# A change to a kernel

A Trainium2 kernel in raw Bass. Each change is traced through the code before it is run; then its result is given, and at the end why.

## The inputs

The reference program's inputs, by name, type and shape:

~~~text
x: float32 [16, 64, 512]
ctx_4096: float32 [16, 64, 512]
pos_BxS2: int32 [16, 64]
mask_BxSxS2_ik0: int32 [16, 64, 64]
L0_xattn_Wq: float32 [64, 64]
L0_xattn_bq: float32 [64]
L0_xattn_Wk: float32 [64, 64]
L0_xattn_bk: float32 [64]
L0_xattn_Wv: float32 [64, 64]
L0_xattn_bv: float32 [64]
L0_xattn_Wo: float32 [64, 64]
L0_xattn_bo: float32 [64]
L0_ffn_gate_w: float32 [512, 8]
L0_ffn_expert_w: float32 [8, 512, 512]
L1_ffn_gate_w: float32 [512, 8]
L1_ffn_up_w: float32 [512, 1024]
L1_ffn_down_w: float32 [1024, 512]
L1_ffn_fc1_w: float32 [512, 256]
L1_ffn_fc2_w: float32 [256, 512]
L1_ffn_expert_w: float32 [256, 256]
L1_ffn_ln_gamma: float32 [512]
L1_ffn_ln_beta: float32 [512]
L2_xattn_Wq: float32 [512, 4096]
L2_xattn_Wk: float32 [512, 1024]
L2_xattn_Wv: float32 [512, 1024]
L2_xattn_Wo: float32 [4096, 512]
L2_ffn_weight: float32 [512, 512]
L2_ffn_bias: float32 [512]
L2_ffn_centroids: float32 [64, 512]
L2_ffn_assignments: int32 [512]
L3_xattn_Wq: float32 [512, 512]
L3_xattn_bq: float32 [512]
L3_xattn_Wk: float32 [512, 512]
L3_xattn_bk: float32 [512]
L3_xattn_Wv: float32 [512, 512]
L3_xattn_bv: float32 [512]
L3_xattn_interference: float32 [16, 4, 4]
L3_xattn_amp: float32 [1]
L3_xattn_Wo: float32 [512, 512]
L3_xattn_bo: float32 [512]
L3_ffn_c1_w: float32 [16, 512]
L3_ffn_c2_w: float32 [1792, 16]
L3_ffn_w1: float32 [1792, 512]
L3_ffn_w2t: float32 [1792, 512]
~~~

## The kernel

This version passes the check below. Parts that the changes do not touch are left out, as marked.

~~~python
from contextlib import ExitStack
import numpy as np
import concourse.bass as bass
from concourse import mybir
F32 = mybir.dt.float32
F32R = mybir.dt.float32r
I32 = mybir.dt.int32
U32 = mybir.dt.uint32
ALU = mybir.AluOpType
ACT = mybir.ActivationFunctionType
AX = mybir.AxisListType.X
P = 128
B, S, D = 16, 64, 512
# ... lines 14 to 16 left out
HALF = N // 2
EPS = 1e-5
NEG = -1e9
H0, WIN = 8, 16
HD0 = S // H0
PADL = WIN // 2
KW = D + WIN - 1
# ... lines 24 to 52 left out
    at, cols = {}, 0
    for name, a in parts.items():
        at[name] = (cols, cols + a.shape[1])
# ... lines 56 to 109 left out
X, XT, CT, C, CONST = 0, 4096, 8192, 12288, 16384
CONST_AT = constants()[1]
NCONST = (max(b for _, b in CONST_AT.values()) + 7) // 8 * 8
SMALL = CONST + NCONST
R = (SMALL + 1024 + 7) // 8 * 8
WORDS = 53200
STAT, MEAN, RSTD, HALVES, NBIAS, W0 = SMALL, SMALL + 48, SMALL + 64, SMALL + 72, SMALL + 80, SMALL + 96
# ... lines 117 to 121 left out
    def __init__(self, sem, base=0, total=None):
        self.sem, self.base, self.total = sem, base, total
# ... lines 124 to 126 left out
class Machine:
    def __init__(self, nc, ctx, dram, out):
        self.nc, self.ctx, self.dram, self.out = nc, ctx, dram, out
        self.at = (nc.sbuf_base + 31) // 32 * 32
        self.A = self.buf("arena", 0, R)
        self.plain, self.split, self.words = None, None, 0
        self.bank = ctx.enter_context(nc.psum_tensor("banks", [P, 8, 512], F32))
# ... lines 134 to 138 left out
    def sem(self, name, total=None):
        if self.fresh:
            self.fresh -= 1
            s = Sem(self.ctx.enter_context(self.nc.semaphore(name)), 0, total)
        else:
            old = self.spare.pop(0)
            s = Sem(old.sem, old.base + old.total, total)
        if total:
            self.spare.append(s)
        return s
    def buf(self, name, at, words, dtype=F32):
        assert at + words <= WORDS and at % 8 == 0
        return self.nc.alloc_sbuf_tensor_at(name, [P, words], dtype, offset=self.at + 4 * at)
    def use(self, name, words, split=0):
        self.words = words
        self.plain = self.buf(name, R, words)
        self.split = self.buf(name + "_split", R + words, split, F32R) if split else None
    def f(self, at, n, *shape):
        if at < R:
            t = self.A[:, at:at + n]
        elif at < R + self.words:
            t = self.plain[:, at - R:at - R + n]
        else:
            return self.r(at, n, *shape).bitcast(F32)
        return shaped(t, shape)
    def r(self, at, n, *shape):
        at -= R + self.words
        assert at >= 0
        return shaped(self.split[:, at:at + n], shape)
    def const(self, name):
        lo, hi = CONST_AT[name]
        return self.A[:, CONST + lo:CONST + hi]
    def load(self, sp, to, src, sem, part=P):
        sp.dma_start(self.f(to, src.shape[-1])[0:part, :], src).then_inc(sem.sem, 16)
    def own(self, v, ins):
        ins.then_inc(self.vector_self.sem, 1)
        self.vector_own += 1
        v.wait_ge(*self.vector_self(self.vector_own))
    def moments(self, v, norm, t):
        f = self.f
        self.own(v, v.bn_stats(f(STAT + 6 * t, 6), f(X + t * D, D)))
        ins = v.bn_aggr(f(MEAN + 2 * t, 2), f(STAT + 6 * t, 6))
        if t % 4 == 3:
            self.own(v, ins)
            var = f(MEAN + 2 * (t - 3), 8, 4, 2)[:, :, 1]
            v.tensor_scalar(f(RSTD + t - 3, 4), var, EPS, None, ALU.add).then_inc(self.var_done.sem, 1)
    def rsqrt(self, g, norm):
        if norm == 0:
            g.wait_ge(*self.half_set(1))
        for h in range(2):
            self.rsqrt_half(g, norm, h)
    def rsqrt_half(self, g, norm, h):
        f = self.f
        g.wait_ge(*self.var_done(2 * norm + h + 1))
        g.tensor_tensor(f(RSTD + 4 * h, 4), f(RSTD + 4 * h, 4), f(HALVES, 4), ALU.pow).then_inc(self.rstd_done.sem, 1)
    def scale(self, v, norm, xn):
        f = self.f
        for t in range(NT):
            if t % 4 == 0:
                v.wait_ge(*self.rstd_done(2 * norm + t // 4 + 1))
            v.tensor_scalar(f(xn + t * D, D), f(X + t * D, D), f(MEAN + 2 * t, 1), f(RSTD + t, 1), ALU.subtract,
                            ALU.mult).then_inc(self.xn_done.sem, 1)
def mm(pe, dst, lhsT, rhs, k=0, n=1):
    return pe.matmul(dst, lhsT=lhsT, rhs=rhs, start=(k == 0), stop=(k == n - 1))
def mm3(pe, dst, lhsT, rhs, k, n):
    for x, (i, j) in enumerate(((0, 0), (0, 1), (1, 0))):
        s = pe.matmul(dst, lhsT=lhsT[i], rhs=rhs[j], start=(k == 0 and x == 0), stop=(k == n - 1 and x == 2))
    return s
def stay_busy(m, pe, b, n):
    for _ in range(n):
        mm(pe, m.bank[:, b, 0:256], m.const("ident"), m.A[:, CONST:CONST + 256])
def turn4(m, pe, b, src):
    for c in range(DC):
        s = pe.transpose(m.bank[:, b, c * P:(c + 1) * P], src[:, c * P:(c + 1) * P], m.const("ident"))
    return s
def spread(t, count, step, n):
    return bass.AP(t.tensor, t.offset, [list(t.ap[0]), [step, count], [1, n]])
def attn0(m):
    f, A, bank, dram = m.f, m.A, m.bank, m.dram
    m.use("window", 2 * NT * KW + (1 + WIN) * D, 2 * WIN * D)
    K0, V0 = R, R + NT * KW
# ... lines 220 to 226 stand in the diff
    pads_set, proj_mm, proj_out = (m.sem(n, k) for n, k in (("pads_set", 5), ("proj_mm", 24), ("proj_out", 24)))
    prod_v, prod_g, dots_mm, dots_out, max_done = (
        m.sem(n, k) for n, k in (("prod_v", 48), ("prod_g", 48), ("dots_mm", 128), ("dots_out", 16), ("max", 16)))
# ... lines 230 to 236 stand in the diff
    TURN = (0, 2, 1, 4, 6, 3, 7, 5)
    PAIRS = ((0, 2), (1, 3), (4, 6), (5, 7))
    todo = ([("k", t) for t in range(NT)] + [("v", t) for t in range(4)] + [("q", t) for t in range(NT)]
            + [("v", t) for t in range(4, NT)])
    place, ring = {}, 0
    for what, t in todo:
        if what == "k" and t < 5:
            place[what, t] = t
        elif what == "q" and t in Q_BANK:
            place[what, t] = Q_BANK[t]
        else:
            place[what, t], ring = 5 + ring % 3, ring + 1
    cuts = [slice(c * P, (c + 1) * P) for c in range(4)]
    scale0 = HD0 ** -0.5
    bias0 = f(W0 + 4 * P, 4)
    dots = f(DOTS, WIN * D, WIN, D)
    hi, lo = m.r(ATT, WIN * D, WIN, D), m.r(ATT + WIN * D, WIN * D, WIN, D)
    def over_w(at, cut):
        return f(at, D)[:, cut].unsqueeze(1).broadcast_to([P, WIN, P])
    def sync(sp):
        m.load(sp, W0, dram["w0"], w0_in)
        for h in range(2):
            m.load(sp, C + h * 2048, dram["c"][:, h * 2048:(h + 1) * 2048], c_in[h])
        for h in range(2):
            m.load(sp, X + h * 2048, dram["x"][:, h * 2048:(h + 1) * 2048], x_in[h])
        m.load(sp, CONST, dram["const"], const_in)
    def tensor(pe):
        pe.wait_ge(*w0_in(16))
        for n, (what, t) in enumerate(todo):
            b = place[what, t]
            earlier = [i for i in range(n) if place[todo[i]] == b]
            if earlier:
                pe.wait_ge(*proj_out(earlier[-1] + 1))
            if what == "q":
                pe.wait_ge(*m.xn_done(t + 1))
            else:
                pe.wait_ge(*c_in[t // 4](16))
            mm(pe, bank[:, b, :], f(W0 + "qkv".index(what) * P, P),
               f((XT if what == "q" else C) + t * D, D)).then_inc(proj_mm.sem, 1)
        pe.wait_ge(*const_in(16))
        pe.wait_ge(*proj_out(24))
        at = CONST + CONST_AT["selw"][0] + P - 16
        begun = set()
        for w in range(WIN):
            if w >= 3:
                pe.wait_ge(*max_done(w - 2))
            for t in TURN:
                if t in ON_G:
                    pe.wait_ge(*prod_g(w * 3 + ON_G.index(t) + 1))
                else:
                    pe.wait_ge(*prod_v(w * 3 + [t in ts for ts in ON_V].index(True) + 1))
                sel = A[:, at - 16 * (t % 2):at - 16 * (t % 2) + 32]
                second = (w, t // 2) in begun
                begun.add((w, t // 2))
                pe.matmul(bank[t // 2 * 32:t // 2 * 32 + 32, 5 + w % 3, :], lhsT=sel, rhs=f(PROD + t * D, D),
                          start=not second, stop=second).then_inc(dots_mm.sem, 1)
        for c, cut in enumerate(cuts):
            pe.wait_ge(*exp_done(c + 1))
            for w in range(WIN):
                s = mm(pe, bank[:, c, 0:P], m.const("ident"), dots[:, w, cut], w, WIN)
            s.then_inc(sum_mm.sem, 1)
        stay_busy(m, pe, 7, 22)
# ... lines 299 to 311 stand in the diff
            if n >= 2:
                pe.wait_ge(*av_done(n - 1))
            for x, part in enumerate((hi, lo)):
                for i, t in enumerate(PAIRS[p]):
                    rows = slice(t // 2 * 32, t // 2 * 32 + 32)
# ... lines 317 to 326 stand in the diff
                v.wait_ge(*m.rstd_done(t // 4 + 1))
            v.tensor_scalar(f(XT + t * D, D), f(X + t * D, D), f(MEAN + 2 * t, 1), f(RSTD + t, 1), ALU.subtract,
                            ALU.mult).then_inc(m.xn_done.sem, 1)
        def top(w):
            v.wait_ge(*dots_out(w + 1))
            if w:
                v.wait_ge(*max_done(w))
            else:
                v.wait_ge(*pads_set(5))
            v.tensor_tensor(f(TOP, D), bank[:, 5 + w % 3, :], f(TOP, D), ALU.max).then_inc(max_done.sem, 1)
        v.wait_ge(*x_in[0](16))
        for t in range(4):
            m.moments(v, 0, t)
        v.wait_ge(*x_in[1](16))
        m.moments(v, 0, 4)
        for t in range(4):
            scale(t)
        for t in range(5, NT):
            m.moments(v, 0, t)
        for t in range(4, NT):
            scale(t)
        v.wait_ge(*pads_set(4))
        for w in range(WIN):
            for i, ts in enumerate(ON_V):
                t, n = ts[0], len(ts)
                if w == 0:
                    v.wait_ge(*proj_out(todo.index(("q", ts[-1])) + 1))
                else:
                    v.wait_ge(*dots_mm(NT * (w - 1) + TURN.index(ts[-1]) + 1))
                step = ts[-1] - t
                v.tensor_tensor(spread(f(PROD + t * D, D), n, step * D, D), bank[:, Q_BANK[t]:Q_BANK[t] + n, :],
                                spread(f(K0 + t * KW + w, D), n, step * KW, D), ALU.mult).then_inc(prod_v.sem, 1)
                if i == 1 and w:
                    top(w - 1)
        top(WIN - 1)
        v.wait_ge(*max_done(WIN))
        for cut in cuts:
            v.tensor_tensor(dots[:, :, cut], dots[:, :, cut], over_w(TOP, cut), ALU.subtract).then_inc(sub_done.sem, 1)
        def divide(c):
            v.wait_ge(*sum_mm(c + 1))
            v.reciprocal(f(SUM, D)[:, cuts[c]], bank[:, c, 0:P]).then_inc(sum_done.sem, 1)
            v.wait_ge(*sum_done(c + 1))
            v.tensor_tensor(dots[:, :, cuts[c]], dots[:, :, cuts[c]], over_w(SUM, cuts[c]), ALU.mult).then_inc(att_done.sem, 1)
        def low(c):
            v.wait_ge(*hi_done(c + 1))
            v.tensor_tensor(lo[:, :, cuts[c]], dots[:, :, cuts[c]], hi[:, :, cuts[c]].bitcast(F32),
                            ALU.subtract).then_inc(low_done.sem, 1)
        divide(0)
        for c in range(1, 4):
            divide(c)
# ... lines 377 to 383 stand in the diff
                                       ALU.add).then_inc(add_done.sem, 1)
            for i, t in enumerate(PAIRS[p]):
                v.wait_ge(*add_done(2 * p + i + 1))
                m.moments(v, 1, t)
# ... lines 388 to 398 stand in the diff
        g.memset(f(HALVES, NT), -0.5).then_inc(m.half_set.sem, 1)
        for at in (K0, V0):
            kv = f(at, NT * KW, NT, KW)
            g.memset(kv[:, :, 0:PADL], 0.0).then_inc(pads_set.sem, 1)
            g.memset(kv[:, :, PADL + D:KW], 0.0).then_inc(pads_set.sem, 1)
        g.memset(f(TOP, D), -3e38).then_inc(pads_set.sem, 1)
        m.rsqrt(g, 0)
        g.wait_ge(*pads_set(4))
        for w in range(WIN):
            for t in ON_G:
                if w == 0:
                    g.wait_ge(*proj_out(todo.index(("q", t)) + 1))
                else:
                    g.wait_ge(*dots_mm(NT * (w - 1) + TURN.index(t) + 1))
# ... lines 413 to 421 stand in the diff
    def scalar(act):
        act.wait_ge(*w0_in(16))
        for n, (what, t) in enumerate(todo):
            act.wait_ge(*proj_mm(n + 1))
            b = bank[:, place[what, t], :]
            if what == "q":
                to = b if t in Q_BANK else f(XT + t * D, D)
            else:
                to = f((K0 if what == "k" else V0) + t * KW + PADL, D)
            j = "qkv".index(what)
            act.activation(to, b, ACT.Identity, bias=bias0[:, j:j + 1]).then_inc(proj_out.sem, 1)
        for w in range(WIN):
            act.wait_ge(*dots_mm(NT * (w + 1)))
            act.activation(f(DOTS + w * D, D), bank[:, 5 + w % 3, :], ACT.Copy).then_inc(dots_out.sem, 1)
        act.activation(seltr[:, :], f(CONST + CONST_AT["selt"][0], NT * P), ACT.Copy).then_inc(selt_done.sem, 1)
        for c, cut in enumerate(cuts):
            act.wait_ge(*sub_done(c + 1))
            act.activation(dots[:, :, cut], dots[:, :, cut], ACT.Exp, scale=scale0).then_inc(exp_done.sem, 1)
        for c, cut in enumerate(cuts):
            act.wait_ge(*att_done(c + 1))
            act.activation(hi[:, :, cut], dots[:, :, cut], ACT.Copy).then_inc(hi_done.sem, 1)
    m.end = add_done(NT)
    return tensor, vector, scalar, pool, sync
def gate_rows(m, act, mm_sem, mm_at, out_sem, to):
    for h in range(2):
        act.wait_ge(*mm_sem(mm_at + h + 1))
        act.activation(m.f(to + h * HALF, HALF)[0:E0, :], m.bank[0:E0, 4 + h, :], ACT.Copy).then_inc(out_sem.sem, 1)
def gate_turn(m, pe, rows_done, turned, to):
    pe.wait_ge(*rows_done(2))
    for t in range(NT):
        s = pe.transpose(m.bank[:, 7, t * E0:(t + 1) * E0], m.f(to + t * P, P)[0:E0, :], m.const("ident")[0:E0, 0:E0])
    s.then_inc(turned.sem, 1)
def ffn0(m):
    f, r, A, bank, dram = m.f, m.r, m.A, m.bank, m.dram
    LOT = DC * D
    XN, WREP = R, R + 4096
    GATE = R + 4096 + 128
    LOG = GATE + 32
    TOP8, IDX, TMP = LOG + 64, LOG + 128, LOG + 192
    STAGED = R + 6144
    XTS = R + 12288
    EXS = XTS + 8192
    GS = EXS + 4096
    m.use("experts", 12288, 16384)
    gate_in, ct_in = m.sem("gate0_in"), m.sem("ct_in")
    expert_in = [m.sem(f"expert_in{j}") for j in range(3)]
    xlo = m.sem("ffn0_xlo", NT)
    ghi, glo, gate_mm, rows_done, gate_turned = (
        m.sem(f"ffn0_{n}", k) for n, k in (("ghi", 1), ("glo", 1), ("gate_mm", 2), ("rows", 2), ("gturned", 1)))
    gap_done, frac_done, wrep_done = m.sem("ffn0_gap", 1), m.sem("ffn0_frac", 1), m.sem("ffn0_wrep", 1)
    ehi, elo, expert_mm = (m.sem(f"ffn0_{n}", k) for n, k in (("ehi", E0), ("elo", E0), ("expert_mm", E0 * NT)))
    x_done = m.sem("ffn0_x")
    m.nmax_done, m.ke_done = m.sem("attn1_nmax", NT), m.sem("attn1_ke", NT)
    m.staged_free, m.products = elo(E0), expert_mm(E0 * NT)
    KE = XN
    start = m.end
    xs = [r(XTS + x * DC * N, DC * N, DC, N) for x in (0, 1)]
    m.ct_in = ct_in
    def es(e, c):
        return [r(EXS + e % 2 * 2 * LOT + x * LOT + c * D, D) for x in (0, 1)]
    def sync(sp):
        sp.wait_ge(*start)
        m.load(sp, GATE, dram["gate0"], gate_in)
        for e in range(3):
            m.load(sp, STAGED + e * LOT, dram["expert0"][:, e * LOT:(e + 1) * LOT], expert_in[e])
        m.load(sp, CT, dram["ct"], ct_in)
        for e in range(3, E0):
            sp.wait_ge(*elo(e - 2))
            m.load(sp, STAGED + e % 3 * LOT, dram["expert0"][:, e * LOT:(e + 1) * LOT], expert_in[e % 3])
    def tensor(pe):
        pe.wait_ge(*start)
        for t in range(NT):
            pe.wait_ge(*m.xn_done(8 + t + 1))
            if t >= 4:
                pe.wait_ge(*xlo(t - 3))
            turn4(m, pe, t % 4, f(XN + t * D, D)).then_inc(m.turned.sem, 1)
        pe.wait_ge(*xlo(NT))
        pe.wait_ge(*glo(1))
        for h in range(2):
            for c in range(DC):
# ... lines 502 to 505 left out
        for e in range(E0):
            pe.wait_ge(*elo(e + 1))
            for t in range(NT):
                if e:
                    pe.wait_ge(*x_done((e - 1) * NT + t + 1))
                elif t == 7:
# ... lines 512 to 515 left out
    def vector(v):
# ... lines 517 to 535 left out
        m.own(v, v.tensor_scalar(f(TMP + 8, NT), f(TMP, NT), 1.0, None, ALU.add))
# ... lines 537 to 545 left out
        v.tensor_tensor(f(WREP, 64, E0, NT), pick[0], pick[1], ALU.add).then_inc(wrep_done.sem, 1)
# ... lines 547 to 549 left out
        for e in range(E0):
            for t in range(NT):
                v.wait_ge(*expert_mm(e * NT + t + 1))
                x = f(X + t * D, D)
                v.scalar_tensor_tensor(x, bank[:, t, :], f(WREP + e * NT + t, 1), x, ALU.mult, ALU.add).then_inc(x_done.sem, 1)
# ... lines 555 to 597 left out
GATEH, GATEL, LOG1, TOP1, RW1, NMAX1, KSUM1 = (W0 + x for x in (0, 32, 64, 128, 192, 200, 208))
def attn1(m):
    f, A, bank, dram = m.f, m.A, m.bank, m.dram
# ... lines 601 to 620 left out
    wide_mm, q_done, o_mm, x_done = (m.sem(f"attn1_{n}", NT) for n in ("wide_mm", "q", "o_mm", "x"))
# ... lines 622 to 627 left out
    def tensor(pe):
# ... lines 629 to 637 left out
        for t in range(NT):
# ... lines 639 to 642 left out
            for c in range(DC):
                s = mm(pe, bank[:, 2 + t % 2, 0:P], f(KET + c * N + t * P, P), f(CT + c * N + t * P, P), c, DC)
            s.then_inc(kv_mm.sem, 1)
        for t in range(NT):
            at = CONST + CONST_AT["selw"][0] + P - 16 - 16 * (t % 2)
            pe.wait_ge(*xe_done(t + 1))
            s = mm(pe, bank[t // 2 * 32:t // 2 * 32 + 32, 4, :], A[:, at:at + 32], f(XN + t * D, D), t % 2, 2)
        s.then_inc(sums_mm.sem, 1)
        pe.wait_ge(*lat_in(16))
        for j in range(NL):
            for k in range(NL):
                s = mm(pe, bank[:, 6 + j, :], f(EXT + k * LAT1 + j * P, P), f(FC2 + k * D, D), k, NL)
            s.then_inc(prod_mm.sem, 1)
        pe.wait_ge(*rsum_done(1))
        def widen(t):
# ... lines 658 to 660 left out
            mm(pe, bank[:, t % 2, :], A[:, at:at + P], f(KE, D)).then_inc(wide_mm.sem, 1)
        def mix(c, k):
            if k == 0 and c >= 2:
                pe.wait_ge(*mix_out(c - 1))
            s = mm(pe, bank[:, 5 - c % 2, :], f(FC1T + k * D + c * P, P), f(PROD1 + k * D, D), k, NL)
# ... lines 666 to 670 left out
        for t in range(NT):
# ... lines 672 to 676 left out
            mm(pe, bank[:, 6 + t % 2, :], f(KV + t * P, P), f(XN + t * D, D)).then_inc(o_mm.sem, 1)
            mix(t // NL, t % NL)
    def vector(v):
# ... lines 680 to 690 left out
        def query(t):
            v.wait_ge(*wide_mm(t + 1))
# ... lines 693 to 695 left out
        for t in range(NT):
# ... lines 697 to 700 left out
            v.tensor_tensor(x, bank[:, 6 + t % 2, :], x, ALU.add).then_inc(x_done.sem, 1)
# ... lines 702 to 718 left out
        for hi, at, done in ((ups[0], UP, up_hi), (downs[0], DOWN, down_hi)):
# ... lines 720 to 751 left out
def ffn1(m):
    f, bank, dram = m.f, m.bank, m.dram
# ... lines 754 to 758 left out
    SQ, BETA = (W0 + 256, R + 33280), C + 3584
# ... lines 760 to 856 left out
    def vector(v):
# ... lines 858 to 887 left out
        v.tensor_tensor(f(RW, NT), top[:, :, 0], top[:, :, 1], ALU.add).then_inc(rw_done.sem, 1)
        for n in range(1, NU1):
            square(n)
        def total(t):
# ... lines 892 to 894 left out
            v.tensor_tensor(y, bank[:, t % 4, :], y, ALU.add).then_inc(ln_var.sem, 1)
# ... lines 896 to 898 left out
            v.tensor_scalar(f(RSTD + t, 1), f(MEAN + 2 * t + 1, 1), EPS, None, ALU.add).then_inc(ln_var.sem, 1)
# ... lines 900 to 902 left out
        def final(t):
# ... lines 904 to 906 left out
            v.tensor_tensor(x, y_of(t), x, ALU.add).then_inc(x_done.sem, 1)
            v.wait_ge(*x_done(t + 1))
            m.moments(v, 4, t)
        def positions():
# ... lines 911 to 913 left out
            m.own(v, v.tensor_tensor(pos, pos, wrap, ALU.add))
# ... lines 915 to 919 left out
            m.own(v, v.tensor_scalar(keep, fill, -1.0, 1.0, ALU.mult, ALU.add))
# ... lines 921 to 978 left out
    def pool(g):
# ... lines 980 to 983 left out
        def beta(t):
            x = f(X + t * D, D)
            g.tensor_tensor(x, x, f(BETA, D), ALU.add).then_inc(beta_done.sem, 1)
# ... lines 987 to 1025 left out
def attn2(m):
    f, r, bank, dram, nc = m.f, m.r, m.bank, m.dram, m.nc
    STG_Q, STG_O, STG_KV = R, R + 2048, R + 4096
    QT, SC = XT, C + 2048
# ... lines 1030 to 1032 left out
    KT = CONST + CONST_AT["selt"][0]
# ... lines 1034 to 1039 left out
    NB = 4
# ... lines 1041 to 1067 left out
    def group_load(sp, g, lo, hi, to, sem):
        sp.dma_start(f(to, hi - lo), dram["attn2"][g, :, lo:hi]).then_inc(sem.sem, 16)
# ... lines 1070 to 1085 left out
    def tensor(pe):
# ... lines 1087 to 1093 left out
        def take(u):
            if u not in at_ring and u[0] == "k":
                pe.wait_ge(*score_read(2 * u[1] - 1 + u[2]))
            elif u not in at_ring:
                pe.wait_ge(*turn_out(4 * u[1] - 3 + u[2]))
            elif at_ring[u] >= NB:
                old = ring[at_ring[u] - NB]
                if old[0] == "v":
                    pe.wait_ge(*bank_a(2 * old[1] + old[2] + 1))
                else:
                    vector_has(pe, old)
            return bank[:, place(u), :]
        def k_rows(g, h):
            to = take(("k", g, h, 0))
            for c in range(DC):
                s = mm(pe, to, f(STG_KV + g % 2 * 1024 + c * D2, D2), f(CT + c * N + h * HALF, HALF), c, DC)
            s.then_inc(use_mm.sem, 1)
        def q_rows(g, q, h, between=None, pieces=False):
            to = take(("q", g, q, h))
            for c in range(DC):
                if pieces and c % 2 == 0:
                    pe.wait_ge(*wq_lo(2 * g - 1 + c // 2))
                s = mm3(pe, to, [w[:, c * QH2 * D2 + q * D2:][:, 0:D2] for w in wqs],
# ... lines 1117 to 1121 left out
        def v_rows(g, h):
            to = take(("v", g, h, 0))
            for t in range(4):
                for c in range(DC):
                    s = mm(pe, to[:, t * P:(t + 1) * P], f(CT + c * N + (4 * h + t) * P, P),
                           f(STG_KV + g % 2 * 1024 + DC * D2 + c * D2, D2), c, DC)
            s.then_inc(use_mm.sem, 1)
        def score(h, c):
            for bb, hp in [(bb, hp) for bb in range(8) for hp in range(2)][4 * c:4 * c + 4]:
                at = (bb // 2 * 4 + hp * 2 + bb % 2) * 64
                s = mm(pe, bank[:, 4 + at // 512, at % 512:at % 512 + 64],
# ... lines 1133 to 1148 left out
        def apply(g, h):
            for k in range(2):
# ... lines 1151 to 1153 left out
                for bp in (2 * k, 2 * k + 1):
                    for b2, to in enumerate(pair):
                        rows = slice(b2 * 64, b2 * 64 + 64)
                        s = mm(pe, to[:, (bp % 2) * 256:(bp % 2 + 1) * 256], vn[rows, (4 * h + bp) * P:(4 * h + bp + 1) * P],
# ... lines 1158 to 1160 left out
        def output(g, t, h):
            vector_has(pe, ("a", g, h, 1 if t < 2 else 3))
            to = take(("o", g, t, h))
            for q in range(QH2):
                s = mm3(pe, to, [x[:, q, t * P:(t + 1) * P] for x in ats], [w[:, q * D:(q + 1) * D] for w in wos], q, QH2)
# ... lines 1166 to 1224 left out
    def vector(v):
# ... lines 1226 to 1240 left out
        def rotary_add(u):
            i, h = at_turn[u], u[2] if u[0] == "k" else u[3]
            rot, qc = f(ROT + i % 2 * HALF, HALF), f(QC + i % 2 * HALF, HALF)
            if u[0] == "k":
                to = f(KT + h * HALF, HALF)
            else:
                to = f(QT + h * QH2 * HALF, QH2 * HALF, 8, QH2, S)[:, :, u[2], :]
# ... lines 1248 to 1250 left out
            v.tensor_tensor(to, qc, rot, ALU.add).then_inc(rot_add.sem, 1)
# ... lines 1252 to 1254 left out
        def softmax_top(g, h):
# ... lines 1256 to 1263 left out
            m.own(v, v.tensor_tensor(s4, s4, mn, ALU.add))
            m.own(v, v.tensor_reduce(top, rows, axis=AX, op=ALU.max))
            v.tensor_tensor(rows, rows, top.unsqueeze(2).broadcast_to([P, 16, 64]), ALU.subtract).then_inc(sub_done.sem, 1)
        def softmax_sum(g, h):
            rows, tot = f(SC + h * 1024, 1024, 16, 64), f(SOFT + 32 * h + 16, 16)
            v.wait_ge(*exp_done(2 * g + h + 1))
            m.own(v, v.tensor_reduce(tot, rows, axis=AX, op=ALU.add))
# ... lines 1271 to 1280 left out
        def output_add(g, t, h):
# ... lines 1282 to 1284 left out
            v.tensor_tensor(x, bank[:, place(u), :], x, ALU.add).then_inc(bank_v.sem, 1)
# ... lines 1286 to 1328 left out
    def scalar(act):
# ... lines 1330 to 1332 left out
        for j, to in ((0, COS), (1, SIN)):
            for h in range(2):
                act.wait_ge(*rope_mm(2 * j + h + 1))
                act.activation(to[:, h * HALF:(h + 1) * HALF], bank[:, 4 + 2 * j + h, :], ACT.Copy).then_inc(rope_out.sem, 1)
# ... lines 1337 to 1440 left out
C1S, C1H = W0, W0 + 384
MIX, SI, BVB = R + 11296, R + 8736, R + 6144
def ffn2(m):
    f, bank, dram = m.f, m.bank, m.dram
# ... lines 1445 to 1465 left out
    def tensor(pe):
# ... lines 1467 to 1476 left out
        for t in range(NT):
            for c in range(DC):
                s = mm(pe, bank[:, 7, t * NCL:(t + 1) * NCL], f(XT + c * N + t * P, P), f(CENT + c * NCL, NCL), c, DC)
        s.then_inc(dots_mm.sem, 1)
        def dense(t):
            if t >= 4:
                pe.wait_ge(*y_done(t - 3))
            for c in range(DC):
                s = mm(pe, bank[:, t % 4, :], f(XT + c * N + t * P, P), f(WT + c * D, D), c, DC)
# ... lines 1486 to 1489 left out
        for t in range(NT):
            s = mm(pe, bank[0:NCL, 6, 0:1], f(DT + t * NCL, NCL), f(ONES, 1), t, NT)
# ... lines 1492 to 1495 left out
        mm(pe, bank[:, 5, :], f(QSEL + 32, P)[0:NCL, :], f(AHOT, D)[0:NCL, :]).then_inc(rsel_mm.sem, 1)
        for t in range(3, NT):
            dense(t)
    def vector(v):
# ... lines 1500 to 1505 left out
        m.own(v, v.tensor_tensor(f(ASG, D), f(ASG, D), f(AHOT, D), ALU.add))
# ... lines 1507 to 1510 left out
        for T in range(DC):
# ... lines 1512 to 1515 left out
            v.tensor_tensor(mix, mix, m.const("ident"), ALU.add)
# ... lines 1517 to 1525 left out
        m.own(v, v.tensor_reduce(top8, dt, axis=AX, op=ALU.add))
# ... lines 1527 to 1535 left out
        def with_bias(t):
# ... lines 1537 to 1539 left out
            v.tensor_tensor(f(YS[t % 2], D), bank[:, t % 4, :], f(CENT + DC * NCL, D), ALU.add).then_inc(y_done.sem, 1)
        with_bias(0)
        for t in range(NT):
# ... lines 1543 to 1546 left out
            v.scalar_tensor_tensor(x, f(YS[t % 2], D), f(QSEL + t, 1), x, ALU.mult, ALU.add).then_inc(x_done.sem, 1)
# ... lines 1548 to 1571 left out
def attn3(m):
    f, A, bank, dram = m.f, m.A, m.bank, m.dram
    BQK, BKM, BVS = R + 8760, R + 8768, R + 6656
    FW = {"k": R + 24576, "q": R + 26624, "v": R + 28672}
    KX, QT, VN, OT, XN = R + 12288, R + 16384, C, R + 20480, R + 20480
    VX, PT, VD, W1 = R + 26624, R + 8832, R, R
    ONE, INV, KRAW = W0 + 768, R + 10880, R + 11296
# ... lines 1579 to 1612 left out
    def tensor(pe):
# ... lines 1614 to 1618 left out
        for i, w in enumerate("vkq"):
            for c in range(DC):
# ... lines 1621 to 1623 left out
                for T in range(DC):
                    to, mix = bank[:, 4 + n % 4, T * P:(T + 1) * P], f(MIX + T * P, P)
                    if w == "v":
                        to, mix = to.rearrange("p (h m d) -> p h m d", h=4, m=M3), by_state(MIX + T * P)
                    s = mm(pe, to, f(W3 + "qkv".index(w) * 2048 + T * D + c * P, P), mix)
                s.then_inc(fold_mm.sem, 1)
        pe.wait_ge(*fold_out(12))
        for j in range(8):
            mm(pe, bank[:, 6, j:j + 1], f(MIX + j % DC * P, P), f(SM3 + j, 1))
        for T in range(DC):
            s = mm(pe, bank[:, 7, T * P:(T + 1) * P].rearrange("p (h m d) -> p h m d", h=4, m=M3),
# ... lines 1635 to 1637 left out
        for t in range(NT):
            if t >= 6:
                pe.wait_ge(*bias_out(2))
            for c in range(DC):
                s = mm(pe, bank[:, t, :], f(CT + c * N + t * P, P), f(FW["v"] + c * D, D), c, DC)
            s.then_inc(vn_mm.sem, 1)
        def k_rows(T, h, b, chunks):
            for c in chunks:
                s = mm(pe, bank[:, b, :], f(FW["k"] + c * D + T * P, P), f(CT + c * N + h * HALF, HALF), c, DC)
            if chunks[-1] == DC - 1:
                s.then_inc(k_mm.sem, 1)
        def q_rows(i):
# ... lines 1650 to 1652 left out
            for c in range(DC):
                s = mm(pe, bank[:, 4 + i % 4, :], f(FW["q"] + c * D + T * P, P), f(XT + c * N + h * HALF, HALF), c, DC)
# ... lines 1655 to 1666 left out
        def score(j):
# ... lines 1668 to 1674 left out
            for p in range(2):
                for b2 in range(2):
                    b = 4 * u + 2 * p + b2
                    for h in range(4):
                        rows = slice(32 * h, 32 * h + 32)
                        s = mm(pe, bank[b2 * S:(b2 + 1) * S, h, p * 256:(p + 1) * 256], f(QT + T * N + b * S, S)[rows, :],
# ... lines 1681 to 1692 left out
        def times_v(j):
# ... lines 1694 to 1702 left out
            for p in range(2):
                for b2 in range(2):
                    b = 4 * u + 2 * p + b2
                    for a in range(2):
                        for h in range(4):
                            mm(pe, bank[32 * h:32 * h + 32, 6, (2 * p + b2) * S:(2 * p + b2 + 1) * S],
                               f(VX + (b * 2 + a) * P + 32 * h, 32), f(PT + (h * 4 + p * 2 + a) * P + b2 * S, S), a, 2)
            for p in range(2):
                for a in range(2):
                    for h in range(4):
                        s = mm(pe, bank[32 * h:32 * h + 32, 6, 256 + p * P:256 + (p + 1) * P], f(ONE + 32 * a, 32),
# ... lines 1714 to 1725 left out
        for j in range(NU):
# ... lines 1727 to 1734 left out
            if n < 2 * DC:
# ... lines 1736 to 1738 left out
                elif j % 2:
# ... lines 1740 to 1744 left out
    def vector(v):
# ... lines 1746 to 1750 left out
        for t in range(NT):
            v.wait_ge(*vn_mm(t + 1))
            v.tensor_tensor(f(VN + t * D, D), bank[:, t, :], f(BVS, D), ALU.add).then_inc(vn_out.sem, 1)
# ... lines 1754 to 1836 left out
    def pool(g):
        g.memset(f(ONE, 64), 0.0).then_inc(zero_set.sem, 1)
        for t in range(NT):
            x = f(X + t * D, D)
            g.wait_ge(*m.xn_done(40 + t + 1))
            g.tensor_tensor(x, x, f(SM3 + 29, D), ALU.add).then_inc(bo_done.sem, 1)
# ... lines 1843 to 1854 left out
        def keys(T, h):
            g.wait_ge(*k_raw(2 * T + h - 1))
            g.wait_ge(*score_mm(UN * (T - 1) + 2 * h + 2))
            for k in range(M3):
                s = g.tensor_scalar(f(KX + h * 2048, 2048, 8, M3, S)[:, :, k, :], f(KRAW, HALF, 8, S),
                                    m.const("is_m")[:, k:k + 1], f(BKM + T * M3 + k, 1), ALU.mult, ALU.add)
# ... lines 1861 to 1867 left out
def ffn3(m):
    f, bank, dram = m.f, m.bank, m.dram
# ... lines 1870 to 1887 left out
    hturned, ht_hi, ht_lo, out_mm, x_done = (m.sem(f"ffn3_{n}") for n in ("hturned", "ht_hi", "ht_lo", "out_mm", "x"))
# ... lines 1889 to 1898 left out
    def tensor(pe):
        pe.wait_ge(*m.wo3_in(16))
        def project(t):
# ... lines 1902 to 1904 left out
            for c in range(DC):
                s = mm(pe, bank[:, t % 4, :], f(OT + c * N + t * P, P), f(WO3 + c * D, D), c, DC)
# ... lines 1907 to 1920 left out
        def inter(u):
# ... lines 1922 to 1924 left out
            mm(pe, bank[:, u % 2, 0:wd], low[0:96, t * P:(t + 1) * P], c2s[0:96, j * D:j * D + wd]).then_inc(inter_mm.sem, 1)
# ... lines 1926 to 1933 left out
        def out(w):
# ... lines 1935 to 1938 left out
            elif j == 0 and t:
# ... lines 1940 to 1945 left out
            s.then_inc(out_mm.sem, 1)
# ... lines 1947 to 1981 left out
    def vector(v):
        v.wait_ge(*c1_hi(1))
        v.tensor_tensor(c1s[1][:, :], f(C1S, DC * 96), c1s[0][:, :].bitcast(F32), ALU.subtract).then_inc(c1_lo.sem, 1)
        def add_wo(t):
# ... lines 1986 to 1988 left out
            v.tensor_tensor(x, bank[:, t % 4, :], x, ALU.add).then_inc(wo_add.sem, 1)
# ... lines 1990 to 2042 left out
        def h_low(w):
# ... lines 2044 to 2046 left out
            if w >= 2:
                v.wait_ge(*out_mm(w - 1))
# ... lines 2049 to 2057 left out
        for u in range(2, NU + 2):
# ... lines 2059 to 2065 left out
            if units[u - 2][1] == 3:
                t = units[u - 2][0]
                x = f(X + t * D, D)
                v.wait_ge(*out_mm(u - 1))
                v.tensor_tensor(x, bank[:, 6 + t % 2, :], x, ALU.add).then_inc(x_done.sem, 1)
    def scalar(act):
# ... lines 2072 to 2107 left out
        for w in range(NU):
# ... lines 2109 to 2111 left out
            if w >= 2:
                act.wait_ge(*out_mm(w - 1))
# ... lines 2114 to 2168 left out
~~~

## The check

Each version is built for the chip and then run in the instruction-level simulator with its race detector on. The run must end, and the outputs must be finite and agree with the reference within bounds. A version can fail by a data race, a semaphore race, a deadlock, NaN or inf, wrong values, a read of memory that it has not written, or a refusal by the build. The simulator fills memory that was never written with NaN and refuses most reads of bytes that still belong to an earlier tile.

## Change 1, to the kernel above

~~~diff
--- before.py
+++ after.py
@@ -220,7 +220,10 @@
     TOP, PROD = V0 + NT * KW, CT
     DOTS = TOP + D
     ATT = DOTS + WIN * D
-    AV, SLOTS, SUM = DOTS, 8, PROD + 2048
+    SLOTS, SUM = [DOTS + j * 2 * D for j in range(8)] + [K0 + j * 2 * D for j in range(4)], PROD + 2048
+    NS, NQ = len(SLOTS), WIN // 4
+    def four_done(q):
+        return fours[q % 3](16 * (q // 3 + 1))
     seltr = m.buf("selt_split", CT, NT * P, F32R)
     w0_in, const_in = m.sem("w0_in", 16), m.sem("const_in", 16)
     x_in, c_in = [m.sem(f"x_in{h}", 16) for h in range(2)], [m.sem(f"c_in{h}", 16) for h in range(2)]
@@ -230,7 +233,8 @@
     sub_done, exp_done, sum_mm, sum_done, att_done, hi_done, low_done = (
         m.sem(n, 4) for n in ("sub", "exp0", "sum_mm", "sum_done", "att", "att_hi", "att_low"))
     selt_done, wide_mm, av_done, pair_done, out_mm = (
-        m.sem(n, k) for n, k in (("selt_done", 1), ("wide_mm", 64), ("av_done", 64), ("pair_done", 32), ("out0_mm", 32)))
+        m.sem(n, k) for n, k in (("selt_done", 1), ("wide_mm", 64), ("av_done", 64), ("pair_done", 32), ("out0_mm", 16)))
+    fours = [m.sem(f"four_done{i}") for i in range(3)]
     add_done = m.sem("add0_done", NT)
     ON_V, ON_G = ((0, 2), (4, 6), (7,)), (1, 3, 5)
     Q_BANK = {0: 0, 2: 1, 4: 2, 6: 3, 7: 4}
@@ -299,13 +303,12 @@
         pe.wait_ge(*selt_done(1))
         pe.wait_ge(*low_done(4))
         def to_out(k):
-            p = k // 8
-            pe.wait_ge(*pair_done(k + 1))
-            if k % 8 == 0 and p >= 2:
+            p = k // NQ
+            pe.wait_ge(*four_done(k))
+            if k % NQ == 0 and p >= 2:
                 pe.wait_ge(*add_done(2 * (p - 1)))
             for i in range(2):
-                s = mm(pe, bank[:, 4 + p % 2 * 2 + i, :], f(W0 + 3 * P, P), f(AV + (2 * k % SLOTS * 2 + i) * D, D),
-                       k % 8, 8)
+                s = mm(pe, bank[:, 4 + p % 2 * 2 + i, :], f(W0 + 3 * P, P), f(SLOTS[4 * k % NS] + i * D, D), k % NQ, NQ)
             s.then_inc(out_mm.sem, 1)
         for n in range(4 * WIN):
             p, w = n // WIN, n % WIN
@@ -317,10 +320,10 @@
                     s = pe.matmul(bank[:, n % 2 * 2 + i, :], lhsT=seltr[rows, t * P:(t + 1) * P], rhs=part[rows, w, :],
                                   start=x == 0, stop=x == 1)
             s.then_inc(wide_mm.sem, 1)
-            if n % 2 and n >= 5:
-                to_out((n - 5) // 2)
-        to_out(30)
-        to_out(31)
+            if n % 4 == 1 and n >= 9:
+                to_out((n - 9) // 4)
+        to_out(14)
+        to_out(15)
     def vector(v):
         def scale(t):
             if t % 4 == 0:
@@ -377,7 +380,7 @@
             low(c - 1)
         low(3)
         def add(p):
-            v.wait_ge(*out_mm(8 * (p + 1)))
+            v.wait_ge(*out_mm(NQ * (p + 1)))
             for i, t in enumerate(PAIRS[p]):
                 x = f(X + t * D, D)
                 v.scalar_tensor_tensor(x, bank[:, 4 + p % 2 * 2 + i, :], bias0[:, 3:4], x, ALU.add,
@@ -388,11 +391,17 @@
         for n in range(4 * WIN):
             p, w = n // WIN, n % WIN
             v.wait_ge(*wide_mm(n + 1))
-            if n >= SLOTS:
-                v.wait_ge(*out_mm((n - SLOTS) // 2 + 1))
-            v.tensor_tensor(f(AV + n % SLOTS * 2 * D, 2 * D, 2, D), bank[:, n % 2 * 2:n % 2 * 2 + 2, :],
+            if n >= NS:
+                old = n - NS
+                if old % 4 == 0:
+                    v.wait_ge(*out_mm(old // 4 + 1))
+                elif old % 4 == 2:
+                    v.wait_ge(*four_done(old // 4))
+                else:
+                    v.wait_ge(*pair_done(old // 2 + 1))
+            v.tensor_tensor(f(SLOTS[n % NS], 2 * D, 2, D), bank[:, n % 2 * 2:n % 2 * 2 + 2, :],
                             spread(f(V0 + PAIRS[p][0] * KW + w, D), 2, 2 * KW, D), ALU.mult).then_inc(av_done.sem, 1)
-            if w == 7 and p:
+            if w == 11 and p:
                 add(p - 1)
         add(3)
     def pool(g):
@@ -413,9 +422,12 @@
                 g.tensor_tensor(f(PROD + t * D, D), f(XT + t * D, D), f(K0 + t * KW + w, D),
                                 ALU.mult).then_inc(prod_g.sem, 1)
         for k in range(2 * WIN):
-            at = AV + 2 * k % SLOTS * 2 * D
+            to, other = (f(SLOTS[(2 * k + x) % NS], 2 * D) for x in (0, 1))
             g.wait_ge(*av_done(2 * k + 2))
-            g.tensor_tensor(f(at, 2 * D), f(at, 2 * D), f(at + 2 * D, 2 * D), ALU.add).then_inc(pair_done.sem, 1)
+            g.tensor_tensor(to, to, other, ALU.add).then_inc(pair_done.sem, 1)
+            if k % 2:
+                g.wait_ge(*pair_done(k + 1))
+                g.dma_start(f(SLOTS[(2 * k - 2) % NS], 2 * D), to, accum_op=ALU.add).then_inc(fours[k // 2 % 3].sem, 16)
             if k == 27:
                 m.rsqrt_half(g, 1, 0)
         m.rsqrt_half(g, 1, 1)
~~~

### Trace

1. The hunks in order.
- Hunk 1 replaces `AV, SLOTS = DOTS, 8` by a list of 12 addresses (8 in DOTS, 4 in K0). It adds `NS`, `NQ` and `four_done`.
- Hunk 2 cuts the `out0_mm` total from 32 to 16 and adds three `fours` semaphores.
- Hunk 3 makes PE `to_out` run once per four products, into banks 4 to 7, reading `SLOTS[4*k % NS]`.
- Hunk 4 moves the PE call points: `n % 4 == 1 and n >= 9`, then 14 and 15.
- Hunk 5 makes `add` wait on `out_mm(NQ*(p+1))`.
- Hunk 6 gives vector products new slot waits and moves `add` to `w == 11`.
- Hunk 7 has Pool add pairs and, for odd k, issue an accumulating DMA on `fours`.

2. Addresses. KW = 527, so K0 = R to R+4216, V0 = R+4216 to R+8432, TOP = R+8432, DOTS = R+8944 and ATT = R+17136. `m.use` gives 2·8·527 + 17·512 = 17136 plain words. Slots 0 to 7 cover DOTS to R+17136, exactly the end of plain. Slots 8 to 11 cover R to R+4096, below V0. Every `f(SLOTS[..], 2*D)` stays in plain, and no space is added.

3. May slots 8 to 11 be written when n = 8 arrives? K0 is read by vector and Pool in the dot products. Vector's `top(WIN - 1)` waits `dots_out(16)`. Act gave that after `dots_mm(128)`, and PE gave the last of those after `prod_g(48)` and `prod_v(48)`. All K0 readers are therefore complete before the softmax, and the products come later. Act's K projections precede those reads.

4. May slots 0 to 7 be written over `dots`? PE's sums are awaited by `divide` through `sum_mm`, act's high part by `low` through `hi_done`, and vector's own low reads by PE's `low_done(4)` before `wide_mm`, on which each product waits. That area is free.

5. Pool by hand. k = 0: waits `av_done(2)`, slot 0 += slot 1. k = 1: waits `av_done(4)`, slot 2 += slot 3, waits `pair_done(2)`, and the DMA adds slot 2 into slot 0 on `fours[0]`. k = 13: slot 26 % 12 = 2 += slot 3, and the DMA goes into slot 24 % 12 = 0 on `fours[6 % 3]` = `fours[0]`. k = 31: slot 62 % 12 = 2, DMA into slot 60 % 12 = 0, on `fours[15 % 3]` = `fours[0]`. NS is even, so a pair never wraps apart. The wait on `pair_done(k + 1)` covers both the destination (pair k−1) and the source (pair k), including stragglers among the Q7 cores.

6. Is the DMA legal? It is issued from GpSimd, fp32 to fp32, SBUF to SBUF. The Trainium skill's page on DMA ties accumulation to SWDGE, which this is, and speaks of accumulating destinations in SBUF. A row is 1024 elements, under the stated CCE limit of 2048. Each element is named once. The same page warns that another DMA's write to the destination bytes during an accumulate is lost. The next users of the destination are PE, which waits `four_done(k)`, and the vector rewrite, taken next.

7. Slot reuse, first trip. n = 12 (old 0) waits `out_mm(1)`, so PE has read the sum in slot 0. n = 13 (old 1) waits `pair_done(1)`, covering Pool's read of slot 1. n = 14 (old 2) waits `four_done(0)`, covering the DMA's read of slot 2. n = 15 (old 3) waits `pair_done(2)`. A middle trip, n = 34: old 22, 22 % 4 = 2, `four_done(5)` = `fours[2](32)`; slot 22 % 12 = 10 is the source of DMA q = 5 (k = 11, slot 22 % 12). Last, n = 63: old 51, `pair_done(26)`, and pair 25 reads slots 50 and 51. Each reader of each slot kind has a wait.

8. Can `fours` be met early by another DMA's increments? DMA q and q+3 share a semaphore, and the skill warns about two in flight on one. DMA 3 is issued after `av_done(16)`. That needs product 12, hence `out_mm(1)`, hence PE's finished `four_done(0)`; and product 14, hence vector's own `four_done(0)`. At most one DMA per semaphore is in flight, and both waits on 16 are over before 32 is approached. q = 15 counts `fours[0]` to 96 = 16·(5+1), matching `four_done(15)`.

9. PE order. `to_out(0)` falls at n = 9 and needs products 0 to 3. At n = 13 `to_out(1)` needs products to 7. At n = 61 it is `to_out(13)`, then 14 and 15: sixteen increments, equal to the new total. Could PE and vector block each other? Product 12 needs `out_mm(1)`, issued after wide 9, while wide 9 needs only `av_done(8)`. Wide 13 needs `av_done(12)`, that is products 0 to 11. Product 60 needs `out_mm(13)`, from `to_out(12)` at n = 57. After the loop products 62 and 63 need `four_done(12)` and `pair_done(26)`, both earlier. No cycle appears.

10. The `add` positions. `add(p-1)` at n = 16p+11 needs `out_mm(4p)`, whose last comes at PE n = 16p+5; vector at that n already has `wide_mm(16p+12)`. PE's bank reuse: k = 8 waits `add_done(2)` (add(0), vector n = 27) while PE is at n = 41; k = 12 waits `add_done(4)` (add(1), n = 43) at n = 57. Both are met. Groups of four with `k % NQ, NQ` start at the first matmul and alternate bank pairs 4,5 and 6,7, so no accumulation is broken and vector reads a pair PE is not writing.

11. Pool at k = 27 runs `rsqrt_half(g, 1, 0)` after `av_done(56)`. The variance for tiles 0 to 3 appears after `add(1)` at n = 43, before product 55. The second half waits on `add(3)`, which needs DMA 15, already issued. No block.

12. What follows in `ffn0`? XN = R now overlies the K0 slots, and GATE at R+4224 is above them. The printed loads wait `start` = `add_done(8)`, which implies `out_mm(16)`, hence every four and PE read. Vector writes of XN come after its own `add(3)`. The writers in lines left out of `ffn0` cannot be checked.

13. Semaphore supply: three more without totals shift the recycling in `sem`. The value of `fresh` is in lines left out, so neither exhaustion nor a shifted reuse can be argued from the print. `four_done` uses the Sem call, which carries the base.

14. Values: the sum per quad is (p0+p1)+(p2+p3) in fp32, then four matmuls accumulate 16 windows. Only the association changes, so the sums agree within rounding.

15. Weighing: the riskiest access is the accumulating DMA into a slot that PE then reads and vector rewrites. `pe.wait_ge(*four_done(k))` and the three-way wait on `old` close it. No fault follows from the printed lines; the residual risk is the shifted semaphore recycling and the builder's handling of `accum_op`. The forecast is that the version should pass.

Verdict before the run: it passes the check (chance of passing: 84 in 100).

### Result

The version passed the check.

## Why change 1 passed

A near version failed with a semaphore race:

~~~text
SemaphoreRace: Pool (I-1508) increments semaphore 133:four_done from 16 to 32 and is not ordered after PE (I-530)'s wait for it >= 16, which can be met by Pool (I-1502) (incremented it to 16) and also by this update: on hardware the wait may pass after either.
~~~

From that version to this one:

~~~diff
--- before.py
+++ after.py
@@ -223,4 +223,6 @@
     SLOTS, SUM = [DOTS + j * 2 * D for j in range(8)] + [K0 + j * 2 * D for j in range(4)], PROD + 2048
     NS, NQ = len(SLOTS), WIN // 4
+    def four_done(q):
+        return fours[q % 3](16 * (q // 3 + 1))
     seltr = m.buf("selt_split", CT, NT * P, F32R)
     w0_in, const_in = m.sem("w0_in", 16), m.sem("const_in", 16)
@@ -233,5 +235,5 @@
     selt_done, wide_mm, av_done, pair_done, out_mm = (
         m.sem(n, k) for n, k in (("selt_done", 1), ("wide_mm", 64), ("av_done", 64), ("pair_done", 32), ("out0_mm", 16)))
-    four_done = m.sem("four_done")
+    fours = [m.sem(f"four_done{i}") for i in range(3)]
     add_done = m.sem("add0_done", NT)
     ON_V, ON_G = ((0, 2), (4, 6), (7,)), (1, 3, 5)
@@ -303,5 +305,5 @@
         def to_out(k):
             p = k // NQ
-            pe.wait_ge(*four_done(16 * (k + 1)))
+            pe.wait_ge(*four_done(k))
             if k % NQ == 0 and p >= 2:
                 pe.wait_ge(*add_done(2 * (p - 1)))
@@ -395,5 +397,5 @@
                     v.wait_ge(*out_mm(old // 4 + 1))
                 elif old % 4 == 2:
-                    v.wait_ge(*four_done(16 * (old // 4 + 1)))
+                    v.wait_ge(*four_done(old // 4))
                 else:
                     v.wait_ge(*pair_done(old // 2 + 1))
@@ -426,5 +428,5 @@
             if k % 2:
                 g.wait_ge(*pair_done(k + 1))
-                g.dma_start(f(SLOTS[(2 * k - 2) % NS], 2 * D), to, accum_op=ALU.add).then_inc(four_done.sem, 16)
+                g.dma_start(f(SLOTS[(2 * k - 2) % NS], 2 * D), to, accum_op=ALU.add).then_inc(fours[k // 2 % 3].sem, 16)
             if k == 27:
                 m.rsqrt_half(g, 1, 0)
~~~

The easiest break was counting the accumulating DMAs. The line that holds is `return fours[q % 3](16 * (q // 3 + 1))`, with `fours[k // 2 % 3]` at the increment.

In the near version one `four_done` served all sixteen DMAs. DMA 1 is issued after `av_done(8)` and `pair_done(4)`; neither requires PE to have passed its wait for DMA 0, or DMA 0 to have completed. The message says this: Pool's I-1508 takes semaphore 133 from 16 to 32 and is not ordered after PE's wait (I-530) for `>= 16`, which I-1502 can also meet. These are likely DMAs 0 and 1.

With three semaphores the next increment on the same one is DMA q+3. Pool issues it after `av_done(4q+16)`. That includes product 4q+12, which waits `out_mm(q+1)`, given after PE's `four_done(q)`. It also includes product 4q+14, which itself waits `four_done(q)`. Both waiters are past before the semaphore moves again.

The rule comes from the message. The Trainium skill's page on DMA supports it: two DMAs in flight on one semaphore can fill each other's count, so each in-flight slot needs its own. On a chip the near version could read a slot too early (not run).

The trace in hindsight. The forecast was right. Step 8 decided it: it asked whether another DMA's increments could meet a `fours` wait early, and closed it with `out_mm(1)` through product 12 and `four_done(0)` through product 14. Recounted, the general form holds for every q, and DMAs 0, 3, 6, 9, 12 and 15 bring `fours[0]` to 96. Step 7's slot waits (n = 34 on `fours[2](32)`, n = 63 on `pair_done(26)`) also recount.

Steps 12 and 13 left doubts resting on left-out lines: writers in `ffn0`, and semaphore supply and recycling. The result settles them, along with the builder's handling of `accum_op`, for the checker only.

To carry over. When DMAs that can be in flight together replace a compute step, check for each semaphore that the next increment is ordered, for every wait on the previous value, after that wait has passed or after the increments that it counts. Rotating semaphores works if the slot-reuse waits force that order, as the twelve slots, which hold three groups of four products, do here.
